# A change to a kernel

A Trainium2 kernel in raw Bass. Each change is traced through the code before it is run; then its result is given, and at the end why.

## The inputs

From the reference program:

~~~python
kernel_name = 'mk_xattn_seq_d1_seqx_r2_015b94'
~~~

The reference program's inputs, by name, type and shape:

~~~text
x: float32 [2, 2048, 640]
ctx_2048: float32 [2, 77, 1024]
L0_xattn_Wq: float32 [640, 640]
L0_xattn_Wk: float32 [640, 1024]
L0_xattn_Wv: float32 [640, 1024]
L0_xattn_Wk_ip: float32 [640, 1024]
L0_xattn_Wv_ip: float32 [640, 1024]
L0_xattn_Wo: float32 [640, 640]
L0_xattn_bo: float32 [640]
~~~

## The kernel

This version passes the check below. Parts that the changes do not touch are left out, as marked.

~~~python
import numpy as np
from contextlib import ExitStack
import concourse.bass as bass
from concourse import mybir
F32 = mybir.dt.float32
F32R = mybir.dt.float32r
F16 = mybir.dt.float16
ALU = mybir.AluOpType
ACT = mybir.ActivationFunctionType
AX_X = mybir.AxisListType.X
HEADS = 20
P = 128
TB = 512
def xattn_kernel(nc, x, ctx, wq, wk, wv, wo, bo, out):
    NB, _, G, _ = x.shape
    C = G * P
    HG = HEADS // G
    D = C // HEADS
    CC = ctx.shape[1]
    BL = ctx.shape[2]
    B = 2
    L = BL // B
    BPB = NB // B
    NU = NB * G
    TT = TB // P
    SCALE = float(D) ** -0.5
    TINY = 1e-30
    WARM_UP = 8
    RS = 3
    KR = 3 * D + 1
    def exists(t):
        return not isinstance(t, int) or 0 <= t < NB
    def shift(t, g, n):
        return t + (g + n) // G, (g + n) % G
    def nth(t, g):
        return t * G + g
    def slot_uses(t, g):
        return t * len(range(g % RS, G, RS)) + g // RS + 1
    def slot_before(t, g):
        back = next(n for n in range(1, 2 * G) if (g - n) % G % RS == g % RS)
        return shift(t, g, -back)
    def out_tiles(t, g):
        if isinstance(t, int):
            if (t, g) == (NB - 1, G - 2):
                return [(NB - 2, G - 3), (NB - 2, G - 2)]
            if (t, g) == (NB - 1, G - 1):
                return [(NB - 2, G - 1)]
            if t >= NB or (t, g) < (1, 1):
                return []
        return [(t - 1, g - 1) if g >= 1 else (t - 2, G - 1)]
    def filling(t, g):
        return isinstance(t, int) and t * G + g <= G
    def value_group(t, g):
        return (nth(t, g) + 1,) if isinstance(t, int) and -1 <= nth(t, g) < G - 1 else ()
    def query_group(t, g):
        return (nth(t, g) + 3,) if isinstance(t, int) and -2 <= nth(t, g) < G - 3 else ()
    def wo_chunks(t, g):
        return {0: (0, 1), G - 1: ()}.get(g, (g + 1,)) if isinstance(t, int) and t == 0 else ()
    def is_last(t):
        return isinstance(t, int) and t == NB - 1
    def x_split_at(t, g):
        if g != 3 or (isinstance(t, int) and not 1 <= t < NB - 1):
            return None
        return t + 1
    def attn_split_at(t, g):
        if isinstance(t, int) and (t, g) == (NB - 1, G - 1):
            return NB - 1, (0, 1, 2)
        if isinstance(t, int) and t == NB:
            return NB - 1, (3, 4) if g == 0 else ()
        return (t - 1, range(G)) if g == 0 and exists(t - 1) else (t, ())
    def run(engine, step, first, end):
        for g in (G - 2, G - 1):
            step(-1, g)
        for t in range(first):
            for g in range(G):
                step(t, g)
        with engine.Fori(first, end) as t:
            for g in range(G):
                step(t, g)
        for t in range(end, NB):
            for g in range(G):
                step(t, g)
        step(NB, 0)
    LOOP = (2, NB - 2)
    LOOP_PE = (BPB + 1, NB - 1)
    DVE_CHUNKS, POOL_CHUNKS = (1, 3), (0, 2, 4)
    DVE_HEADS, POOL_HEADS = (0,), (1, 2, 3)
    TOP_ACT, TOP_DVE = (0, 1, 2), (3,)
    with ExitStack() as stack:
        def sb(name, shape, dt, into=stack):
            return into.enter_context(nc.sbuf_tensor(name, shape, dt))
        def sem(name):
            return stack.enter_context(nc.semaphore(name))
        def sems(name, n):
            return [sem(f"{name}{i}") for i in range(n)]
        wq_hi = sb("wq_hi", [P, G, C], F32R)
        with ExitStack() as start_up:
            wq_sb = sb("wq_sb", [P, G, C], F32, start_up)
        wq_lo = sb("wq_lo", [P, G, C], F32R)
        wo_hi = sb("wo_hi", [P, G, C], F32R)
        with ExitStack() as start_up:
            wo_sb = sb("wo_sb", [P, G, C], F32, start_up)
        wo_lo = sb("wo_lo", [P, G, C], F32R)
        k_packed = sb("k_packed", [P, G, HG, BL], F32R)
        k_diag = sb("k_diag", [P, G, B, HG * L], F32R)
        v_hi = sb("v_hi", [L, B, C], F16)
        v_lo = sb("v_lo", [L, B, C], F16)
        v_scale = sb("v_scale", [P, G], F32)
        v_inv = sb("v_inv", [P, G], F32)
        bias = sb("bias", [P, G], F32)
        ident = sb("ident", [P, P], F32)
        ones = sb("ones", [L, D], F16)
# ... lines 113 to 115 left out
        q_hi = sb("q_hi", [P, RS, TB], F32R)
        q_lo = sb("q_lo", [P, RS, TB], F32R)
        q_packed = sb("q_packed", [P, RS, HG, TB], F32R)
# ... lines 119 to 122 left out
            k_hi = sb("k_hi", [P, G, BL], F32R, start_up)
            k_lo = sb("k_lo", [P, G, BL], F32R, start_up)
# ... lines 125 to 137 left out
        def bank(name):
            return stack.enter_context(nc.psum_tensor(name, [P, 512], F32))
        ps_q, ps_o, ps_pv, ps_den = bank("ps_q"), bank("ps_o"), bank("ps_pv"), bank("ps_den")
        ps_s = [bank("ps_s0"), bank("ps_s1")]
# ... lines 142 to 146 left out
        def out_bank(t, k):
            if is_last(t):
                return ps_last[k]
            return ps_q if isinstance(t, int) and (t, k) == (NB - 2, G - 2) else ps_o
        bias_in, ctx_in = sem("bias_in"), sems("ctx_in", CC // 2)
        wq_in, wo_in, x_in = sems("wq_in", G), sems("wo_in", G), sems("x_in", G)
        wk_in, wv_in = sems("wk_in", CC), sems("wv_in", G)
        kpack_in, ktop_done, kmid_done = sem("kpack_in"), sem("ktop_done"), sem("kmid_done")
        wq_hi_done, wq_lo_done = sem("wq_hi_done"), sem("wq_lo_done")
        wo_hi_done, wo_lo_done = sem("wo_hi_done"), sem("wo_lo_done")
        warm_ready = sem("warm_ready")
        zero_done, const_done = sem("zero_done"), sem("const_done")
        kproj_done, khi_done, klo_done, diag_done = sem("kproj_done"), sem("khi_done"), sem("klo_done"), sem("diag_done")
        vproj_done, vscale_done, vT_done = sem("vproj_done"), sem("vscale_done"), sem("vT_done")
        vtr_done, vhi_done, vlo_done = sem("vtr_done"), sem("vhi_done"), sem("vlo_done")
        xhi_done, xlo_dve, xlo_pool = sem("xhi_done"), sem("xlo_dve"), sem("xlo_pool")
        q_chunks, qhi_done, qlo_done = sem("q_chunks"), sem("qhi_done"), sem("qlo_done")
        qtop_act, qtop_dve = sem("qtop_act"), sem("qtop_dve")
        pack_in = sems("pack_in", RS)
        PACK = 16 * (2 * HG + 1)
        ms_done, max_done, mT_done, mT_copied = sem("ms_done"), sem("max_done"), sem("mT_done"), sem("mT_copied")
        s_done, pf_done, phi_done = sem("s_done"), sem("pf_done"), sem("phi_done")
        plo_dve, plo_pool = sem("plo_dve"), sem("plo_pool")
        pv_done, rden_done, norm_done = sem("pv_done"), sem("rden_done"), sem("norm_done")
        ahi_done, alo_dve, alo_pool = sem("ahi_done"), sem("alo_dve"), sem("alo_pool")
        o_chunks, outs_done = sem("o_chunks"), sem("outs_done")
        res_in, out_in = sems("res_in", RS), sems("out_in", RS)
        last_done, last_in = sem("last_done"), sem("last_in")
        block = stack.enter_context(nc.Block())
        @block.sync
        def _(sp):
            def load_x(t, chunks):
                for c in chunks:
                    if exists(t - 1):
                        sp.wait_ge(q_chunks, G * nth(t - 1, 0) + c + 1)
                    sp.dma_start(x_f[:, c, :], x[t, :, c, :]).then_inc(x_in[c], 16)
            for c in range(CC):
                if c % 2 == 0:
                    sp.dma_start(ctx_sb[:, c:c + 2, :], ctx[:, c:c + 2, :]).then_inc(ctx_in[c // 2], 16)
                sp.dma_start(wk_sb[:, c, :], wk[:, c, :]).then_inc(wk_in[c], 16)
            for g in range(G):
                sp.dma_start(wq_sb[:, g, :], wq[:, g, :]).then_inc(wq_in[g], 16)
                if g == 0:
                    load_x(0, range(G))
                    sp.dma_start(bias[:, :], bo).then_inc(bias_in, 16)
                sp.dma_start(wv_sb[:, g, :], wv[:, g, :]).then_inc(wv_in[g], 16)
            sp.wait_ge(klo_done, G)
            for i in range(HG):
                sp.dma_start(k_packed[2 * D:3 * D, :, i, :].bitcast(F32),
                             k_lo[D * i:D * (i + 1), :, :].bitcast(F32)).then_inc(kpack_in, 16)
            def load_max(t, g):
                sp.wait_ge(mT_copied, nth(t, g) + 1)
                sp.dma_start(q_packed[3 * D:KR, g % RS, :, :].bitcast(F32).rearrange("o i (a c) -> o (i a) c", c=P),
                             mxT[:, g % RS, :].bitcast(F32)).then_inc(pack_in[g % RS], 16)
            def pack_q(t, g):
                for row, src, done in ((2 * D, q_hi, qhi_done), (D, q_lo, qlo_done)):
                    sp.wait_ge(done, nth(t, g) + 1)
                    for i in range(HG):
                        sp.dma_start(q_packed[row:row + D, g % RS, i, :].bitcast(F32),
                                     src[D * i:D * (i + 1), g % RS, :].bitcast(F32)).then_inc(pack_in[g % RS], 16)
            def step(t, g):
                if exists(shift(t, g, 1)[0]):
                    load_max(*shift(t, g, 1))
                xt = t + 2 if g == G - 1 else t + 1
                if exists(xt) and not (isinstance(xt, int) and xt == 0):
                    early = isinstance(xt, int) and xt == 1
                    load_x(xt, ({G - 1: (0, 1), 0: (2, 3), 1: (4,)} if early else
                                {G - 1: (0,), 0: (1,), 1: (2,), 2: (3, 4)}).get(g, ()))
                for c in wo_chunks(t, g):
                    sp.dma_start(wo_sb[:, c, :], wo[:, c, :]).then_inc(wo_in[c], 16)
                if exists(shift(t, g, 2)[0]):
                    pack_q(*shift(t, g, 2))
            run(sp, step, *LOOP)
        @block.gpsimd
        def _(pool):
            nc.gpsimd.memset(k_diag[:, :, :, :].bitcast(F32), 0.0).then_inc(const_done, 1)
            pool.wait_ge(const_done, 1)
            nc.gpsimd.memset(k_packed[3 * D:KR, :, :, :].bitcast(F32), -1.0).then_inc(const_done, 1)
            pool.wait_ge(const_done, 2)
            nc.gpsimd.memset(ones[:, :], 1.0).then_inc(const_done, 1)
            pool.wait_ge(const_done, 3)
            nc.gpsimd.memset(ident[:, :], 0.0).then_inc(zero_done, 1)
            pool.wait_ge(zero_done, 1)
            nc.gpsimd.affine_select(out=ident[:, :], in_=ident[:, :], compare_op=ALU.not_equal, fill=1.0,
                                    base=0, pattern=[[-1, P]], channel_multiplier=1).then_inc(const_done, 1)
            def x_low(t, chunks):
                for c in chunks:
                    pool.wait_ge(xhi_done, G * t + c + 1)
                    nc.gpsimd.tensor_tensor(x_lo[:, c, :], x_f[:, c, :], x_hi[:, c, :].bitcast(F32),
                                            ALU.subtract).then_inc(xlo_pool, 1)
            def p_low(t, g, i):
                pool.wait_ge(phi_done, HG * nth(t, g) + i + 1)
                pool.wait_ge(pf_done, HG * nth(t, g) + i + 1)
                if exists(shift(t, g, -1)[0]):
                    pool.wait_ge(pv_done, nth(t, g))
                nc.gpsimd.tensor_tensor(p_lo[:, i, :], p_f[:, i, :], p_hi[:, i, :],
                                        ALU.subtract).then_inc(plo_pool, 1)
            def attn_low(t, chunks):
                for c in chunks:
                    pool.wait_ge(ahi_done, G * t + c + 1)
                    nc.gpsimd.tensor_tensor(attn_lo[:, c, :], attn[:, c, :], attn_hi[:, c, :].bitcast(F32),
                                            ALU.subtract).then_inc(alo_pool, 1)
            x_low(0, POOL_CHUNKS)
            for i in range(HG):
                pool.wait_ge(khi_done, G)
                if i >= 1:
                    pool.wait_ge(ktop_done, i)
                nc.gpsimd.tensor_copy(k_packed[0:D, :, i, :],
                                      k_hi[D * i:D * (i + 1), :, :].bitcast(F32)).then_inc(ktop_done, 1)
            def wo_low(c):
                pool.wait_ge(wo_hi_done, c + 1)
                nc.gpsimd.tensor_tensor(wo_lo[:, c, :], wo_sb[:, c, :], wo_hi[:, c, :].bitcast(F32),
                                        ALU.subtract).then_inc(wo_lo_done, 1)
            def step(t, g):
                xt, (at, chunks) = x_split_at(t, g), attn_split_at(t, g)
                mine = [c for c in POOL_CHUNKS if c in chunks]
                if xt is not None:
                    x_low(xt, POOL_CHUNKS[:2])
                if exists(t):
                    p_low(t, g, 1)
                if xt is not None:
                    x_low(xt, POOL_CHUNKS[2:])
                attn_low(at, mine[:1])
                if exists(t):
                    p_low(t, g, 2)
                    p_low(t, g, 3)
                attn_low(at, mine[1:])
                if isinstance(t, int) and (t, g) == (0, 2):
                    x_low(1, POOL_CHUNKS)
                for c in wo_chunks(*shift(t, g, -1)):
                    wo_low(c)
            run(pool, step, *LOOP)
        @block.scalar
        def _(act):
            def x_high(t, chunks):
                for c in chunks:
                    act.wait_ge(x_in[c], 16 * (t + 1))
                    if exists(t - 1):
                        act.wait_ge(q_chunks, G * nth(t - 1, G - 1) + c + 1)
                    nc.scalar.copy(x_hi[:, c, :], x_f[:, c, :]).then_inc(xhi_done, 1)
            def start_k():
                for g in range(G):
                    act.wait_ge(kproj_done, g + 1)
                    nc.scalar.copy(k_hi[:, g, :], ps_k[g][:, 0:BL]).then_inc(khi_done, 1)
            def diagonal_k(b, heads):
                act.wait_ge(const_done, 1)
                act.wait_ge(khi_done, G)
                for i in heads:
                    rows = slice(D * i, D * (i + 1))
                    nc.scalar.copy(k_diag[rows, :, b, L * i:L * (i + 1)],
                                   k_hi[rows, :, L * b:L * (b + 1)].bitcast(F32)).then_inc(diag_done, 1)
            def w_high(w_in, w_sb, w_hi, done, chunks):
                for c in chunks:
                    act.wait_ge(w_in[c], 16)
                    nc.scalar.copy(w_hi[:, c, :], w_sb[:, c, :]).then_inc(done, 1)
            def v_high(g):
                act.wait_ge(vtr_done, B * (g + 1))
                nc.scalar.copy(v_hi[:, :, P * g:P * (g + 1)],
                               ps_vt.rearrange("l (b c) -> l b c", b=B)).then_inc(vhi_done, 1)
            def q_high(t, g):
                act.wait_ge(q_chunks, G * (nth(t, g) + 1))
                if exists(slot_before(t, g)[0]):
                    act.wait_ge(s_done, HG * (nth(*slot_before(t, g)) + 1))
                nc.scalar.copy(q_hi[:, g % RS, :], ps_q[:, :]).then_inc(qhi_done, 1)
            def q_top(t, g):
                act.wait_ge(qhi_done, nth(t, g) + 1)
                for i in TOP_ACT:
                    nc.scalar.copy(q_packed[0:D, g % RS, i, :],
                                   q_hi[D * i:D * (i + 1), g % RS, :].bitcast(F32)).then_inc(qtop_act, 1)
            def attn_high(t, chunks):
                for c in chunks:
                    act.wait_ge(norm_done, G * t + c + 1)
                    if exists(t - 1):
                        act.wait_ge(o_chunks, G * nth(t - 1, G - 1) + c + 1)
                    nc.scalar.copy(attn_hi[:, c, :], attn[:, c, :]).then_inc(ahi_done, 1)
            def exponentials(t, g, i):
                act.wait_ge(s_done, HG * nth(t, g) + i + 1)
                if exists(shift(t, g, -1)[0]):
                    if i in DVE_HEADS:
                        act.wait_ge(plo_dve, len(DVE_HEADS) * (nth(t, g) - 1) + DVE_HEADS.index(i) + 1)
                    else:
                        act.wait_ge(plo_pool, len(POOL_HEADS) * (nth(t, g) - 1) + POOL_HEADS.index(i) + 1)
                nc.scalar.activation(p_f[:, i, :], ps_s[i % 2][0:L, :], ACT.Exp,
                                     scale=SCALE).then_inc(pf_done, 1)
                if exists(shift(t, g, -1)[0]):
                    act.wait_ge(pv_done, nth(t, g))
                nc.scalar.activation(p_hi[:, i, :], ps_s[i % 2][0:L, :], ACT.Exp,
                                     scale=SCALE).then_inc(phi_done, 1)
            def copy_max(t, g):
                act.wait_ge(mT_done, nth(t, g) + 1)
                if exists(slot_before(t, g)[0]):
                    act.wait_ge(s_done, HG * (nth(*slot_before(t, g)) + 1))
                nc.scalar.copy(mxT[:, g % RS, :], ps_mT).then_inc(mT_copied, 1)
            def load_residual(t, k):
                if is_last(t):
                    return
                if exists(slot_before(t, k)[0]):
                    act.wait_ge(outs_done, nth(*slot_before(t, k)) + 1)
                act.dma_start(x_res[:, k % RS, :], x[t, :, k, :]).then_inc(res_in[k % RS], 16)
            def store(t, k):
                act.wait_ge(outs_done, nth(t, k) + 1)
                if is_last(t):
                    act.dma_start(out[t, k], x_f[:, k, :]).then_inc(last_in, 16)
                    return
                act.dma_start(out[t, k], out_sb[:, k % RS, :]).then_inc(out_in[k % RS], 16)
            w_high(wq_in, wq_sb, wq_hi, wq_hi_done, (0,))
            x_high(0, range(G))
            start_k()
            diagonal_k(0, range(HG))
            def step(t, g):
                xt, (at, chunks) = x_split_at(t, g), attn_split_at(t, g)
                if xt is not None:
                    x_high(xt, range(0, 3))
                if exists(t):
                    exponentials(t, g, 0)
                    exponentials(t, g, 1)
                for tile in out_tiles(*shift(t, g, -1)):
                    store(*tile)
                if xt is not None:
                    x_high(xt, range(3, G))
                attn_high(at, [c for c in (0, 1) if c in chunks])
                if exists(t):
                    exponentials(t, g, 2)
                for v in value_group(t, g):
                    v_high(v)
                if exists(shift(t, g, 1)[0]):
                    copy_max(*shift(t, g, 1))
                if exists(t):
                    exponentials(t, g, 3)
                attn_high(at, [c for c in (2, 3) if c in chunks])
                if exists(shift(t, g, 1)[0]):
                    q_top(*shift(t, g, 1))
                for tile in out_tiles(*shift(t, g, 1)):
                    load_residual(*tile)
                attn_high(at, [c for c in (4,) if c in chunks])
                if exists(shift(t, g, 2)[0]):
                    q_high(*shift(t, g, 2))
                if isinstance(t, int) and (t, g) == (0, 2):
                    x_high(1, range(G))
                w_high(wq_in, wq_sb, wq_hi, wq_hi_done, query_group(t, g))
                if isinstance(t, int) and (t, g) == (-1, G - 2):
                    for i in range(HG):
                        nc.scalar.copy(k_packed[D:2 * D, :, i, :],
                                       k_hi[D * i:D * (i + 1), :, :].bitcast(F32)).then_inc(kmid_done, 1)
                if isinstance(t, int) and t == 0 and g <= 1:
                    diagonal_k(1, range(HG // 2 * g, HG // 2 * (g + 1)))
                w_high(wo_in, wo_sb, wo_hi, wo_hi_done, wo_chunks(*shift(t, g, -1)))
            run(act, step, *LOOP)
            for k in range(G):
                store(NB - 1, k)
            for i in range(RS):
                act.wait_ge(out_in[i], 16 * (NB - 1) * len(range(i, G, RS)))
            act.wait_ge(last_in, 16 * G)
        @block.vector
        def _(dve):
            def start_k():
                for g in range(G):
                    dve.wait_ge(khi_done, g + 1)
                    nc.vector.tensor_tensor(k_lo[:, g, :], ps_k[g][:, 0:BL], k_hi[:, g, :].bitcast(F32),
                                            ALU.subtract).then_inc(klo_done, 1)
            def wq_low(chunks):
                for c in chunks:
                    dve.wait_ge(wq_hi_done, c + 1)
                    nc.vector.tensor_tensor(wq_lo[:, c, :], wq_sb[:, c, :],
                                            wq_hi[:, c, :].bitcast(F32), ALU.subtract).then_inc(wq_lo_done, 1)
            def scale_v(g):
                dve.wait_ge(vproj_done, g + 1)
                nc.vector.tensor_reduce(v_scale[:, g:g + 1], ps_v, AX_X, ALU.max,
                                        apply_absolute_value=True).then_inc(vscale_done, 1)
                dve.wait_ge(vscale_done, 3 * g + 1)
                nc.vector.tensor_scalar(v_scale[:, g:g + 1], v_scale[:, g:g + 1], TINY, None,
                                        ALU.max).then_inc(vscale_done, 1)
                dve.wait_ge(vscale_done, 3 * g + 2)
                nc.vector.reciprocal(v_inv[:, g:g + 1], v_scale[:, g:g + 1]).then_inc(vscale_done, 1)
                dve.wait_ge(vscale_done, 3 * g + 3)
                nc.vector.tensor_scalar(vT[:, :], ps_v, v_inv[:, g:g + 1], None, ALU.mult).then_inc(vT_done, 1)
            def v_low(g):
                dve.wait_ge(vhi_done, g + 1)
                nc.vector.tensor_tensor(v_lo[:, :, P * g:P * (g + 1)], ps_vt.rearrange("l (b c) -> l b c", b=B),
                                        v_hi[:, :, P * g:P * (g + 1)], ALU.subtract).then_inc(vlo_done, 1)
            def x_low(t, chunks):
                for c in chunks:
                    dve.wait_ge(xhi_done, G * t + c + 1)
                    nc.vector.tensor_tensor(x_lo[:, c, :], x_f[:, c, :], x_hi[:, c, :].bitcast(F32),
                                            ALU.subtract).then_inc(xlo_dve, 1)
            def q_low(t, g):
                dve.wait_ge(qhi_done, nth(t, g) + 1)
                nc.vector.tensor_tensor(q_lo[:, g % RS, :], ps_q[:, :], q_hi[:, g % RS, :].bitcast(F32),
                                        ALU.subtract).then_inc(qlo_done, 1)
            def q_top(t, g):
                dve.wait_ge(qhi_done, nth(t, g) + 1)
                for i in TOP_DVE:
                    nc.vector.tensor_copy(q_packed[0:D, g % RS, i, :],
                                          q_hi[D * i:D * (i + 1), g % RS, :].bitcast(F32)).then_inc(qtop_dve, 1)
            def reduce_max(t, g, tt):
                dve.wait_ge(ms_done, TT * nth(t, g) + tt + 1)
                if exists(slot_before(t, g)[0]):
                    dve.wait_ge(mT_done, nth(*slot_before(t, g)) + 1)
                nc.vector.tensor_reduce(mx[:, g % RS, :, tt],
                                        ps_m[tt % 2][:, 0:HG * L].rearrange("p (h k) -> p h k", k=L),
                                        AX_X, ALU.max).then_inc(max_done, 1)
            def p_low(t, g, i):
                dve.wait_ge(phi_done, HG * nth(t, g) + i + 1)
                dve.wait_ge(pf_done, HG * nth(t, g) + i + 1)
                nc.vector.tensor_tensor(p_lo[:, i, :], p_f[:, i, :], p_hi[:, i, :],
                                        ALU.subtract).then_inc(plo_dve, 1)
            def invert_den(t, g, half):
                cols = slice(TB // 2 * half, TB // 2 * (half + 1))
                dve.wait_ge(pv_done, nth(t, g) + 1)
                nc.vector.reciprocal(rden[:, cols], ps_den[:, cols]).then_inc(rden_done, 1)
            def normalise(t, g):
                dve.wait_ge(rden_done, 2 * (nth(t, g) + 1))
                if exists(t - 1):
                    if g in DVE_CHUNKS:
                        dve.wait_ge(alo_dve, len(DVE_CHUNKS) * (t - 1) + DVE_CHUNKS.index(g) + 1)
                    else:
                        dve.wait_ge(alo_pool, len(POOL_CHUNKS) * (t - 1) + POOL_CHUNKS.index(g) + 1)
                nc.vector.scalar_tensor_tensor(attn[:, g, :], ps_pv[:, :], v_scale[:, g:g + 1], rden[:, :],
                                               ALU.mult, ALU.mult).then_inc(norm_done, 1)
            def attn_low(t, c):
                dve.wait_ge(ahi_done, G * t + c + 1)
                nc.vector.tensor_tensor(attn_lo[:, c, :], attn[:, c, :], attn_hi[:, c, :].bitcast(F32),
                                        ALU.subtract).then_inc(alo_dve, 1)
            def finish_out(t, k):
                if is_last(t):
                    dve.wait_ge(last_done, k + 1)
                    nc.vector.scalar_tensor_tensor(x_f[:, k, :], out_bank(t, k)[:, :], bias[:, k:k + 1],
                                                   x_f[:, k, :], ALU.add, ALU.add).then_inc(outs_done, 1)
                    return
                dve.wait_ge(o_chunks, G * (nth(t, k) + 1))
                dve.wait_ge(res_in[k % RS], 16 * slot_uses(t, k))
                if exists(slot_before(t, k)[0]):
                    dve.wait_ge(out_in[k % RS], 16 * slot_uses(*slot_before(t, k)))
                nc.vector.scalar_tensor_tensor(out_sb[:, k % RS, :], out_bank(t, k)[:, :], bias[:, k:k + 1],
                                               x_res[:, k % RS, :], ALU.add, ALU.add).then_inc(outs_done, 1)
            nc.vector.memset(v_hi[:, 0, 0:TB], 1.0).then_inc(warm_ready, 1)
            wq_low((0,))
            x_low(0, DVE_CHUNKS)
            start_k()
            dve.wait_ge(bias_in, 16)
            def step(t, g):
                xt, (at, chunks) = x_split_at(t, g), attn_split_at(t, g)
                last_t, last_g = shift(t, g, -1)
                if isinstance(t, int) and t == NB:
                    attn_low(at, 3)
                if xt is not None:
                    x_low(xt, DVE_CHUNKS[:1])
                for v in value_group(t, g):
                    scale_v(v)
                if exists(shift(t, g, 1)[0]):
                    reduce_max(*shift(t, g, 1), 0)
                    reduce_max(*shift(t, g, 1), 1)
                if exists(t):
                    p_low(t, g, 0)
                if exists(shift(t, g, 1)[0]):
                    reduce_max(*shift(t, g, 1), 2)
                    reduce_max(*shift(t, g, 1), 3)
                if xt is not None:
                    x_low(xt, DVE_CHUNKS[1:])
                if exists(last_t):
                    invert_den(last_t, last_g, 0)
                for v in value_group(t, g):
                    v_low(v)
                if exists(last_t):
                    invert_den(last_t, last_g, 1)
                    normalise(last_t, last_g)
                if exists(shift(t, g, 1)[0]):
                    q_top(*shift(t, g, 1))
                for tile in out_tiles(t, g):
                    finish_out(*tile)
                if 1 in chunks:
                    attn_low(at, 1)
                if exists(shift(t, g, 2)[0]):
                    q_low(*shift(t, g, 2))
                if 1 in chunks and 3 in chunks:
                    attn_low(at, 3)
                wq_low(query_group(t, g))
                if isinstance(t, int) and (t, g) == (0, 2):
                    x_low(1, DVE_CHUNKS)
# ... lines 526 to 529 left out
        def _(pe):
            def warm_up():
                pe.wait_ge(warm_ready, 1)
                for _ in range(WARM_UP):
                    nc.tensor.matmul(ps_q[:, :], v_hi[:, 0, 0:P], v_hi[:, 0, 0:TB], start=True, stop=True)
            def start_k():
                for c in range(CC):
                    pe.wait_ge(ctx_in[c // 2], 16)
                    pe.wait_ge(wk_in[c], 16)
                    for g in range(G):
                        last = nc.tensor.matmul(ps_k[g][:, 0:BL], wk_sb[:, c, P * g:P * (g + 1)], ctx_sb[:, c, :],
                                                start=(c == 0), stop=(c == CC - 1))
                        if c == CC - 1:
                            last.then_inc(kproj_done, 1)
            def project_v(g):
                if g == 0:
                    pe.wait_ge(klo_done, G)
                else:
                    pe.wait_ge(vlo_done, g)
                pe.wait_ge(wv_in[g], 16)
                for c in range(CC):
                    last = nc.tensor.matmul(ps_v, wv_sb[:, g, P * c:P * (c + 1)], ctx_sb[:, c, :],
                                            start=(c == 0), stop=(c == CC - 1))
                last.then_inc(vproj_done, 1)
            def transpose_v(g):
                pe.wait_ge(const_done, 4)
                pe.wait_ge(vT_done, g + 1)
                for b in range(B):
                    nc.tensor.transpose(ps_vt[:, P * b:P * (b + 1)], vT[:, L * b:L * (b + 1)],
                                        ident[:, :]).then_inc(vtr_done, 1)
            def project(ps, w_hi, w_lo, a_hi, a_lo, k, chunks, ready, done):
                for c in chunks:
                    ready(c)
                    for n, (w, a) in enumerate(((w_hi, a_hi), (w_lo, a_hi), (w_hi, a_lo))):
                        last = nc.tensor.matmul(ps[:, :], w[:, k, P * c:P * (c + 1)], a[:, c, :],
                                                start=(c == 0 and n == 0), stop=(c == G - 1 and n == 2))
                    last.then_inc(done, 1)
            def wait_chunk(hi, lo_dve, lo_pool, t, c):
                pe.wait_ge(hi, G * t + c + 1)
                if c in DVE_CHUNKS:
                    pe.wait_ge(lo_dve, len(DVE_CHUNKS) * t + DVE_CHUNKS.index(c) + 1)
                else:
                    pe.wait_ge(lo_pool, len(POOL_CHUNKS) * t + POOL_CHUNKS.index(c) + 1)
            def project_q(t, g, chunks):
                def ready(c):
                    if isinstance(t, int) and t == 0 and c == 0:
                        pe.wait_ge(wq_hi_done, g + 1)
                        pe.wait_ge(wq_lo_done, g + 1)
                    if g == 0:
                        wait_chunk(xhi_done, xlo_dve, xlo_pool, t, c)
                if 0 in chunks and exists(shift(t, g, -1)[0]):
                    pe.wait_ge(qlo_done, nth(t, g))
                project(ps_q, wq_hi, wq_lo, x_hi, x_lo, g, chunks, ready, q_chunks)
            def max_scores(t, g, tt, b):
                if tt == 0:
                    pe.wait_ge(qhi_done, nth(t, g) + 1)
                if tt >= 2:
                    pe.wait_ge(max_done, TT * nth(t, g) + tt - 1)
                elif exists(shift(t, g, -1)[0]):
                    pe.wait_ge(max_done, TT * (nth(t, g) - 1) + tt + 3)
                    pe.wait_ge(mT_copied, nth(t, g))
                nc.tensor.matmul(ps_m[tt % 2][:, 0:HG * L], q_hi[:, g % RS, P * tt:P * (tt + 1)],
                                 k_diag[:, g, b, :], start=True, stop=True).then_inc(ms_done, 1)
            def transpose_max(t, g):
                pe.wait_ge(max_done, TT * (nth(t, g) + 1))
                nc.tensor.transpose(ps_mT, mx[:, g % RS, :, :].rearrange("p i t -> p (i t)"),
                                    ident[:, :]).then_inc(mT_done, 1)
            def scores(t, g, i, b):
                if i == 0:
                    pe.wait_ge(pack_in[g % RS], PACK * slot_uses(t, g))
                    pe.wait_ge(qtop_act, len(TOP_ACT) * (nth(t, g) + 1))
                    pe.wait_ge(qtop_dve, len(TOP_DVE) * (nth(t, g) + 1))
                if i >= 2 or exists(shift(t, g, -1)[0]):
                    pe.wait_ge(phi_done, HG * nth(t, g) + i - 1)
                nc.tensor.matmul(ps_s[i % 2][0:L, :], k_packed[0:KR, g, i, L * b:L * (b + 1)],
                                 q_packed[0:KR, g % RS, i, :], start=True, stop=True).then_inc(s_done, 1)
            def values(t, g, b):
                def attend(v, p, **flags):
                    for i in range(HG):
                        nc.tensor.matmul(ps_pv[D * i:D * (i + 1), :], v[:, b, P * g + D * i:P * g + D * (i + 1)],
                                         p[:, i, :], tile_position=(0, D * i), **flags)
                def add_up(p, **flags):
                    for i in range(HG):
                        last = nc.tensor.matmul(ps_den[D * i:D * (i + 1), :], ones[:, :], p[:, i, :],
                                                tile_position=(0, D * i), **flags)
                    return last
                pe.wait_ge(phi_done, HG * (nth(t, g) + 1))
                if exists(shift(t, g, -1)[0]):
                    pe.wait_ge(norm_done, nth(t, g))
                attend(v_hi, p_hi, start=True, stop=False)
                attend(v_lo, p_hi, start=False, stop=False)
                add_up(p_hi, start=True, stop=False)
                pe.wait_ge(plo_dve, len(DVE_HEADS) * (nth(t, g) + 1))
                pe.wait_ge(plo_pool, len(POOL_HEADS) * (nth(t, g) + 1))
                attend(v_hi, p_lo, start=False, stop=True)
                add_up(p_lo, start=False, stop=True).then_inc(pv_done, 1)
            def project_out(t, k, chunks):
                def ready(c):
                    if k == 0:
                        wait_chunk(ahi_done, alo_dve, alo_pool, t, c)
                if chunks[0] == 0 and out_bank(t, k) is ps_q:
                    pe.wait_ge(qlo_done, NU)
                elif chunks[0] == 0 and exists(shift(t, k, -1)[0]):
                    pe.wait_ge(outs_done, nth(t, k))
                project(out_bank(t, k), wo_hi, wo_lo, attn_hi, attn_lo, k, chunks, ready, o_chunks)
# ... lines 635 to 653 left out
            def batch(t):
                return t // BPB if isinstance(t, int) else B - 1
            def fill(t, g):
# ... lines 657 to 662 left out
                if (t, g) == (-1, G - 1):
                    pe.wait_ge(diag_done, HG)
                    pe.wait_ge(klo_done, G)
                for v in value_group(t, g):
                    project_v(v)
                if value_group(t, g):
                    max_scores(max_t, max_g, 0, batch(max_t))
                    max_scores(max_t, max_g, 1, batch(max_t))
                if (t, g) == (0, 0):
                    pe.wait_ge(kpack_in, 16 * HG)
                    pe.wait_ge(kmid_done, HG)
                    pe.wait_ge(ktop_done, HG)
                if exists(t):
                    scores(t, g, 0, batch(t))
                    scores(t, g, 1, batch(t))
                if exists(last_t):
                    pe.wait_ge(vlo_done, nth(t, g))
                    values(last_t, last_g, batch(last_t))
# ... lines 681 to 696 left out
            def step(t, g):
                max_t, max_g = shift(t, g, 1)
                last_t, last_g = shift(t, g, -1)
                tiles = out_tiles(t, g)
                if filling(t, g):
                    fill(t, g)
                    return
                if isinstance(t, int) and (t, g) == (1, 1):
                    pe.wait_ge(wo_hi_done, G)
                    pe.wait_ge(wo_lo_done, G)
                    pe.wait_ge(diag_done, HG * B)
                values(last_t, last_g, batch(last_t))
                if exists(t):
                    scores(t, g, 0, batch(t))
                    scores(t, g, 1, batch(t))
                if exists(max_t):
                    max_scores(max_t, max_g, 0, batch(max_t))
                    max_scores(max_t, max_g, 1, batch(max_t))
                if tiles:
                    project_out(*tiles[0], (0, 1))
                if exists(max_t):
                    max_scores(max_t, max_g, 2, batch(max_t))
                    max_scores(max_t, max_g, 3, batch(max_t))
                if exists(t):
                    scores(t, g, 2, batch(t))
                if tiles:
                    project_out(*tiles[0], (2, 3))
                if exists(t):
                    scores(t, g, 3, batch(t))
                if exists(max_t):
                    transpose_max(max_t, max_g)
                if tiles:
                    project_out(*tiles[0], (4,))
                if exists(shift(t, g, 2)[0]):
                    project_q(*shift(t, g, 2), range(G))
                for tile in tiles[1:]:
                    project_out(*tile, range(G))
                if isinstance(t, int) and (t, g) == (NB - 1, G - 1):
                    last_tiles(0)
                if isinstance(t, int) and t == NB:
                    for c in range(1, G):
                        last_tiles(c)
            run(pe, step, *LOOP_PE)
def kernel(x, ctx_2048, L0_xattn_Wq, L0_xattn_Wk, L0_xattn_Wv, L0_xattn_Wk_ip, L0_xattn_Wv_ip, L0_xattn_Wo,
# ... lines 741 to 743 left out
    Bn, S, C = x.shape
    _, L, CC = ctx_2048.shape
    G = C // P
    NB = Bn * S // TB
    def w_layout(w):
        w = np.asarray(w)
        return np.ascontiguousarray(w.reshape(w.shape[0], -1, P).transpose(2, 1, 0))
    def by_group(w):
        w = w_layout(w)
        return np.ascontiguousarray(w.reshape(P, -1, G, P).transpose(0, 2, 1, 3).reshape(P, G, -1))
    arrays = {
        "x": np.ascontiguousarray(np.asarray(x).reshape(NB, TB, G, P).transpose(0, 3, 2, 1)),
        "ctx": w_layout(np.asarray(ctx_2048).reshape(Bn * L, CC)),
        "wq": by_group(L0_xattn_Wq),
        "wk": w_layout(L0_xattn_Wk),
        "wv": by_group(L0_xattn_Wv),
        "wo": by_group(L0_xattn_Wo),
        "bo": np.ascontiguousarray(np.asarray(L0_xattn_bo).reshape(G, P).T),
    }
    nc = bacc.Bacc("TRN2", target_bir_lowering=False, num_devices=1)
    aps = [nc.dram_tensor(f"in_{n}", a.shape, mybir.dt.from_np(a.dtype), kind="ExternalInput").ap()
           for n, a in arrays.items()]
    out = nc.dram_tensor("out", (NB, G, P, TB), F32, kind="ExternalOutput").ap()
# ... lines 767 to 771 left out
~~~

## The check

Each version is built for the chip and then run in the instruction-level simulator with its race detector on. The run must end, and the outputs must be finite and agree with the reference within bounds. A version can fail by a data race, a semaphore race, a deadlock, NaN or inf, wrong values, a read of memory that it has not written, or a refusal by the build. The simulator fills memory that was never written with NaN and refuses most reads of bytes that still belong to an earlier tile.

## Change 1, to the kernel above

~~~diff
--- before.py
+++ after.py
@@ -85,7 +85,6 @@
     LOOP_PE = (BPB + 1, NB - 1)
     DVE_CHUNKS, POOL_CHUNKS = (1, 3), (0, 2, 4)
     DVE_HEADS, POOL_HEADS = (0,), (1, 2, 3)
-    TOP_ACT, TOP_DVE = (0, 1, 2), (3,)
     with ExitStack() as stack:
         def sb(name, shape, dt, into=stack):
             return into.enter_context(nc.sbuf_tensor(name, shape, dt))
@@ -101,7 +100,8 @@
         with ExitStack() as start_up:
             wo_sb = sb("wo_sb", [P, G, C], F32, start_up)
         wo_lo = sb("wo_lo", [P, G, C], F32R)
-        k_packed = sb("k_packed", [P, G, HG, BL], F32R)
+        k_packed = sb("k_packed", [P, HG, G, BL], F32R)
+        head_mask = sb("head_mask", [P, HG], F32)
         k_diag = sb("k_diag", [P, G, B, HG * L], F32R)
         v_hi = sb("v_hi", [L, B, C], F16)
         v_lo = sb("v_lo", [L, B, C], F16)
@@ -151,19 +151,18 @@
         bias_in, ctx_in = sem("bias_in"), sems("ctx_in", CC // 2)
         wq_in, wo_in, x_in = sems("wq_in", G), sems("wo_in", G), sems("x_in", G)
         wk_in, wv_in = sems("wk_in", CC), sems("wv_in", G)
-        kpack_in, ktop_done, kmid_done = sem("kpack_in"), sem("ktop_done"), sem("kmid_done")
+        kpack_in = sem("kpack_in")
         wq_hi_done, wq_lo_done = sem("wq_hi_done"), sem("wq_lo_done")
         wo_hi_done, wo_lo_done = sem("wo_hi_done"), sem("wo_lo_done")
         warm_ready = sem("warm_ready")
-        zero_done, const_done = sem("zero_done"), sem("const_done")
+        zero_done, ident_done, mask_done, const_done = sem("zero_done"), sem("ident_done"), sem("mask_done"), sem("const_done")
         kproj_done, khi_done, klo_done, diag_done = sem("kproj_done"), sem("khi_done"), sem("klo_done"), sem("diag_done")
         vproj_done, vscale_done, vT_done = sem("vproj_done"), sem("vscale_done"), sem("vT_done")
         vtr_done, vhi_done, vlo_done = sem("vtr_done"), sem("vhi_done"), sem("vlo_done")
         xhi_done, xlo_dve, xlo_pool = sem("xhi_done"), sem("xlo_dve"), sem("xlo_pool")
         q_chunks, qhi_done, qlo_done = sem("q_chunks"), sem("qhi_done"), sem("qlo_done")
-        qtop_act, qtop_dve = sem("qtop_act"), sem("qtop_dve")
         pack_in = sems("pack_in", RS)
-        PACK = 16 * (2 * HG + 1)
+        PACK = 16 * (3 + 1)
         ms_done, max_done, mT_done, mT_copied = sem("ms_done"), sem("max_done"), sem("mT_done"), sem("mT_copied")
         s_done, pf_done, phi_done = sem("s_done"), sem("pf_done"), sem("phi_done")
         plo_dve, plo_pool = sem("plo_dve"), sem("plo_pool")
@@ -190,20 +189,21 @@
                     load_x(0, range(G))
                     sp.dma_start(bias[:, :], bo).then_inc(bias_in, 16)
                 sp.dma_start(wv_sb[:, g, :], wv[:, g, :]).then_inc(wv_in[g], 16)
-            sp.wait_ge(klo_done, G)
-            for i in range(HG):
-                sp.dma_start(k_packed[2 * D:3 * D, :, i, :].bitcast(F32),
-                             k_lo[D * i:D * (i + 1), :, :].bitcast(F32)).then_inc(kpack_in, 16)
+            for rows, src, done in (((0, D), k_hi, khi_done), ((2 * D,), k_lo, klo_done)):
+                sp.wait_ge(done, G)
+                for row in rows:
+                    sp.dma_start(k_packed[row:row + D, :, :, :].bitcast(F32),
+                                 src[:, :, :].bitcast(F32)).then_inc(kpack_in, 16)
             def load_max(t, g):
                 sp.wait_ge(mT_copied, nth(t, g) + 1)
                 sp.dma_start(q_packed[3 * D:KR, g % RS, :, :].bitcast(F32).rearrange("o i (a c) -> o (i a) c", c=P),
                              mxT[:, g % RS, :].bitcast(F32)).then_inc(pack_in[g % RS], 16)
             def pack_q(t, g):
-                for row, src, done in ((2 * D, q_hi, qhi_done), (D, q_lo, qlo_done)):
+                for rows, src, done in (((2 * D, 0), q_hi, qhi_done), ((D,), q_lo, qlo_done)):
                     sp.wait_ge(done, nth(t, g) + 1)
-                    for i in range(HG):
-                        sp.dma_start(q_packed[row:row + D, g % RS, i, :].bitcast(F32),
-                                     src[D * i:D * (i + 1), g % RS, :].bitcast(F32)).then_inc(pack_in[g % RS], 16)
+                    for row in rows:
+                        sp.dma_start(q_packed[row:row + D, g % RS, :, :].bitcast(F32),
+                                     src[:, g % RS, :].bitcast(F32)).then_inc(pack_in[g % RS], 16)
             def step(t, g):
                 if exists(shift(t, g, 1)[0]):
                     load_max(*shift(t, g, 1))
@@ -219,16 +219,14 @@
             run(sp, step, *LOOP)
         @block.gpsimd
         def _(pool):
-            nc.gpsimd.memset(k_diag[:, :, :, :].bitcast(F32), 0.0).then_inc(const_done, 1)
-            pool.wait_ge(const_done, 1)
-            nc.gpsimd.memset(k_packed[3 * D:KR, :, :, :].bitcast(F32), -1.0).then_inc(const_done, 1)
-            pool.wait_ge(const_done, 2)
-            nc.gpsimd.memset(ones[:, :], 1.0).then_inc(const_done, 1)
-            pool.wait_ge(const_done, 3)
             nc.gpsimd.memset(ident[:, :], 0.0).then_inc(zero_done, 1)
             pool.wait_ge(zero_done, 1)
             nc.gpsimd.affine_select(out=ident[:, :], in_=ident[:, :], compare_op=ALU.not_equal, fill=1.0,
-                                    base=0, pattern=[[-1, P]], channel_multiplier=1).then_inc(const_done, 1)
+                                    base=0, pattern=[[-1, P]], channel_multiplier=1).then_inc(ident_done, 1)
+            pool.wait_ge(ident_done, 1)
+            nc.gpsimd.memset(k_packed[3 * D:KR, :, :, :].bitcast(F32), -1.0).then_inc(const_done, 1)
+            pool.wait_ge(const_done, 1)
+            nc.gpsimd.memset(ones[:, :], 1.0).then_inc(const_done, 1)
             def x_low(t, chunks):
                 for c in chunks:
                     pool.wait_ge(xhi_done, G * t + c + 1)
@@ -247,12 +245,6 @@
                     nc.gpsimd.tensor_tensor(attn_lo[:, c, :], attn[:, c, :], attn_hi[:, c, :].bitcast(F32),
                                             ALU.subtract).then_inc(alo_pool, 1)
             x_low(0, POOL_CHUNKS)
-            for i in range(HG):
-                pool.wait_ge(khi_done, G)
-                if i >= 1:
-                    pool.wait_ge(ktop_done, i)
-                nc.gpsimd.tensor_copy(k_packed[0:D, :, i, :],
-                                      k_hi[D * i:D * (i + 1), :, :].bitcast(F32)).then_inc(ktop_done, 1)
             def wo_low(c):
                 pool.wait_ge(wo_hi_done, c + 1)
                 nc.gpsimd.tensor_tensor(wo_lo[:, c, :], wo_sb[:, c, :], wo_hi[:, c, :].bitcast(F32),
@@ -289,12 +281,12 @@
                     act.wait_ge(kproj_done, g + 1)
                     nc.scalar.copy(k_hi[:, g, :], ps_k[g][:, 0:BL]).then_inc(khi_done, 1)
             def diagonal_k(b, heads):
-                act.wait_ge(const_done, 1)
+                act.wait_ge(mask_done, 1)
                 act.wait_ge(khi_done, G)
                 for i in heads:
-                    rows = slice(D * i, D * (i + 1))
-                    nc.scalar.copy(k_diag[rows, :, b, L * i:L * (i + 1)],
-                                   k_hi[rows, :, L * b:L * (b + 1)].bitcast(F32)).then_inc(diag_done, 1)
+                    nc.scalar.mul(k_diag[:, :, b, L * i:L * (i + 1)],
+                                  k_hi[:, :, L * b:L * (b + 1)].bitcast(F32),
+                                  head_mask[:, i:i + 1]).then_inc(diag_done, 1)
             def w_high(w_in, w_sb, w_hi, done, chunks):
                 for c in chunks:
                     act.wait_ge(w_in[c], 16)
@@ -308,11 +300,6 @@
                 if exists(slot_before(t, g)[0]):
                     act.wait_ge(s_done, HG * (nth(*slot_before(t, g)) + 1))
                 nc.scalar.copy(q_hi[:, g % RS, :], ps_q[:, :]).then_inc(qhi_done, 1)
-            def q_top(t, g):
-                act.wait_ge(qhi_done, nth(t, g) + 1)
-                for i in TOP_ACT:
-                    nc.scalar.copy(q_packed[0:D, g % RS, i, :],
-                                   q_hi[D * i:D * (i + 1), g % RS, :].bitcast(F32)).then_inc(qtop_act, 1)
             def attn_high(t, chunks):
                 for c in chunks:
                     act.wait_ge(norm_done, G * t + c + 1)
@@ -374,8 +361,6 @@
                 if exists(t):
                     exponentials(t, g, 3)
                 attn_high(at, [c for c in (2, 3) if c in chunks])
-                if exists(shift(t, g, 1)[0]):
-                    q_top(*shift(t, g, 1))
                 for tile in out_tiles(*shift(t, g, 1)):
                     load_residual(*tile)
                 attn_high(at, [c for c in (4,) if c in chunks])
@@ -384,10 +369,6 @@
                 if isinstance(t, int) and (t, g) == (0, 2):
                     x_high(1, range(G))
                 w_high(wq_in, wq_sb, wq_hi, wq_hi_done, query_group(t, g))
-                if isinstance(t, int) and (t, g) == (-1, G - 2):
-                    for i in range(HG):
-                        nc.scalar.copy(k_packed[D:2 * D, :, i, :],
-                                       k_hi[D * i:D * (i + 1), :, :].bitcast(F32)).then_inc(kmid_done, 1)
                 if isinstance(t, int) and t == 0 and g <= 1:
                     diagonal_k(1, range(HG // 2 * g, HG // 2 * (g + 1)))
                 w_high(wo_in, wo_sb, wo_hi, wo_hi_done, wo_chunks(*shift(t, g, -1)))
@@ -433,11 +414,6 @@
                 dve.wait_ge(qhi_done, nth(t, g) + 1)
                 nc.vector.tensor_tensor(q_lo[:, g % RS, :], ps_q[:, :], q_hi[:, g % RS, :].bitcast(F32),
                                         ALU.subtract).then_inc(qlo_done, 1)
-            def q_top(t, g):
-                dve.wait_ge(qhi_done, nth(t, g) + 1)
-                for i in TOP_DVE:
-                    nc.vector.tensor_copy(q_packed[0:D, g % RS, i, :],
-                                          q_hi[D * i:D * (i + 1), g % RS, :].bitcast(F32)).then_inc(qtop_dve, 1)
             def reduce_max(t, g, tt):
                 dve.wait_ge(ms_done, TT * nth(t, g) + tt + 1)
                 if exists(slot_before(t, g)[0]):
@@ -480,6 +456,9 @@
                 nc.vector.scalar_tensor_tensor(out_sb[:, k % RS, :], out_bank(t, k)[:, :], bias[:, k:k + 1],
                                                x_res[:, k % RS, :], ALU.add, ALU.add).then_inc(outs_done, 1)
             nc.vector.memset(v_hi[:, 0, 0:TB], 1.0).then_inc(warm_ready, 1)
+            dve.wait_ge(ident_done, 1)
+            nc.vector.tensor_reduce(head_mask[:, :], ident[:, :].rearrange("p (d i) -> p i d", i=HG),
+                                    AX_X, ALU.max).then_inc(mask_done, 1)
             wq_low((0,))
             x_low(0, DVE_CHUNKS)
             start_k()
@@ -510,8 +489,6 @@
                 if exists(last_t):
                     invert_den(last_t, last_g, 1)
                     normalise(last_t, last_g)
-                if exists(shift(t, g, 1)[0]):
-                    q_top(*shift(t, g, 1))
                 for tile in out_tiles(t, g):
                     finish_out(*tile)
                 if 1 in chunks:
@@ -552,7 +529,7 @@
                                             start=(c == 0), stop=(c == CC - 1))
                 last.then_inc(vproj_done, 1)
             def transpose_v(g):
-                pe.wait_ge(const_done, 4)
+                pe.wait_ge(ident_done, 1)
                 pe.wait_ge(vT_done, g + 1)
                 for b in range(B):
                     nc.tensor.transpose(ps_vt[:, P * b:P * (b + 1)], vT[:, L * b:L * (b + 1)],
@@ -597,11 +574,9 @@
             def scores(t, g, i, b):
                 if i == 0:
                     pe.wait_ge(pack_in[g % RS], PACK * slot_uses(t, g))
-                    pe.wait_ge(qtop_act, len(TOP_ACT) * (nth(t, g) + 1))
-                    pe.wait_ge(qtop_dve, len(TOP_DVE) * (nth(t, g) + 1))
                 if i >= 2 or exists(shift(t, g, -1)[0]):
                     pe.wait_ge(phi_done, HG * nth(t, g) + i - 1)
-                nc.tensor.matmul(ps_s[i % 2][0:L, :], k_packed[0:KR, g, i, L * b:L * (b + 1)],
+                nc.tensor.matmul(ps_s[i % 2][0:L, :], k_packed[0:KR, i, g, L * b:L * (b + 1)],
                                  q_packed[0:KR, g % RS, i, :], start=True, stop=True).then_inc(s_done, 1)
             def values(t, g, b):
                 def attend(v, p, **flags):
@@ -669,9 +644,8 @@
                     max_scores(max_t, max_g, 0, batch(max_t))
                     max_scores(max_t, max_g, 1, batch(max_t))
                 if (t, g) == (0, 0):
-                    pe.wait_ge(kpack_in, 16 * HG)
-                    pe.wait_ge(kmid_done, HG)
-                    pe.wait_ge(ktop_done, HG)
+                    pe.wait_ge(kpack_in, 16 * 3)
+                    pe.wait_ge(const_done, 2)
                 if exists(t):
                     scores(t, g, 0, batch(t))
                     scores(t, g, 1, batch(t))
@@ -748,14 +722,17 @@
     def w_layout(w):
         w = np.asarray(w)
         return np.ascontiguousarray(w.reshape(w.shape[0], -1, P).transpose(2, 1, 0))
+    def heads_inside(w):
+        w = np.asarray(w)
+        return w.reshape(G, P * HEADS // C, C // HEADS, -1).transpose(0, 2, 1, 3).reshape(w.shape)
     def by_group(w):
         w = w_layout(w)
         return np.ascontiguousarray(w.reshape(P, -1, G, P).transpose(0, 2, 1, 3).reshape(P, G, -1))
     arrays = {
         "x": np.ascontiguousarray(np.asarray(x).reshape(NB, TB, G, P).transpose(0, 3, 2, 1)),
         "ctx": w_layout(np.asarray(ctx_2048).reshape(Bn * L, CC)),
-        "wq": by_group(L0_xattn_Wq),
-        "wk": w_layout(L0_xattn_Wk),
+        "wq": by_group(heads_inside(L0_xattn_Wq)),
+        "wk": w_layout(heads_inside(L0_xattn_Wk)),
         "wv": by_group(L0_xattn_Wv),
         "wo": by_group(L0_xattn_Wo),
         "bo": np.ascontiguousarray(np.asarray(L0_xattn_bo).reshape(G, P).T),
~~~

### Trace

1. The hunks in order.
 - TOP_ACT/TOP_DVE are removed.
 - k_packed becomes [P, HG, G, BL]; head_mask [P, HG] F32 is new.
 - ktop_done, kmid_done, qtop_act and qtop_dve are removed; ident_done and mask_done are new; PACK goes from 144 to 64.
 - SP: three whole-tile K DMAs; pack_q becomes three whole-tile DMAs.
 - Pool: the k_diag memset and the ktop copies go; ident is built first.
 - ACT: diagonal_k becomes a masked multiply; q_top and the kmid copies go.
 - DVE: head_mask reduce added, q_top removed.
 - PE: waits changed, k_packed index order swapped.
 - Host: heads_inside permutes the rows of Wq and Wk.

2. Host permutation. The code's 20 heads and the five chunks that it names (0 to 4) give G = 5, C = 640, HG = 4, D = 32, KR = 97. `w.reshape(G, P * HEADS // C, C // HEADS, -1).transpose(0, 2, 1, 3)` uses 128·20/640 = 4, so row order becomes g, d, i. Partition p of a projected group is p = 4d + i. Q and K receive the same permutation. V and Wo do not; values slices `P * g + D * i` and writes `ps_pv[D * i:...]`, which is still head-contiguous. Consistent.

3. Mask. `ident[:, :].rearrange("p (d i) -> p i d", i=HG)` reduced by max over d gives mask[p, i] = 1 exactly where p = 4d + i for some d, so p mod 4 = i. This matches step 2. Its in and out are SBUF on VectorE and reduce along the free axis: legal. It waits `ident_done` 1, the affine_select's own increment.

4. Who now zeroes k_diag? The memset is gone. `nc.scalar.mul(k_diag[:, :, b, L * i:L * (i + 1)], ...)` covers all 128 partitions, all G, and columns L·i for i = 0..3, so a full b half is written by four calls. b = 0: diagonal_k(0, range(4)). b = 1: i = 0, 1 at (0,0) and i = 2, 3 at (0,1). PE waits diag_done 4 at (-1, 4) and 8 at (1,1). Off-head entries are k_hi·0 = 0 with k_hi finite, and head entries are k_hi·1, exact. No unwritten byte remains, and writes to b = 1 are disjoint from early reads of b = 0.

5. Operand of the multiply: a [P, 1] AP on ScalarE. The Trainium skill's ScalarE page states that scale may be a [128,1] per-partition pointer operand, so the engine form is legal. It is read after `act.wait_ge(mask_done, 1)`.

6. Start-up cycle? Pool's first two instructions need nothing; they give ident_done. DVE passes its wait and gives mask_done. ACT reaches diagonal_k after w_high, x_high and start_k, which need only loads and PE's K projection. SP issues every start-up load before `sp.wait_ge(done, G)` on khi_done, so khi_done does not wait on a stalled SP. klo_done comes from DVE start_k, after wq_low((0,)) and x_low(0), both fed by ACT. No cycle.

7. K DMAs. Destination rows 0:32, 32:64 and 64:96, each [32, 4, 5, BL]; source [128, 5, BL]. Flat order: destination (d, i, g, l), source ((d i), g, l). Equal counts and equal order. The new [P, HG, G, BL] layout is what makes i precede g. Could one side step partitions in a later dim? As written, each side has partitions only in dim 0: 32 on one, 128 on the other. The Trainium skill's DMA page chooses engines from the slowest dim of each access pattern separately, which allows the two to differ; here both divide by 16. load_max already pairs [1,16,128] with [16,128]. A rewriting of the source into (32, 4) would break that page's partition rule, but no printed line does it.

8. K products. Rows 0 and D hold k_hi, row 2D holds k_lo; q_packed has q_hi at 2D and 0, q_lo at D. The sum is khi·qhi + khi·qlo + klo·qhi, with row 96 = −1 times the maximum. PE waits `kpack_in, 16 * 3`, the full total, and `const_done, 2`, which covers the −1 row and ones. Memset partition 96 is disjoint from the DMAs. The matmul indexes `k_packed[0:KR, i, g, ...]`, matching the new shape.

9. pack_q. Per use of a slot: two q_hi DMAs, one q_lo DMA, one load_max = 4·16 = 64 = PACK. First use waits 64, second 128, and so on. Could a later use fill an earlier count? The next q_high on the slot waits `s_done` of all four heads of slot_before, and copy_max does likewise, so no later DMA on that semaphore is issued until PE has passed its wait. The last use has the same arithmetic. Order check: destination (d, i, c), source ((d i), c). Correct.

10. WAR on q_hi and q_lo now read by whole-tile DMAs. q_high of the next use waits s_done of slot_before, and that score followed the full pack_in count. q_low waits that qhi_done. q_packed rows 0:D, formerly written by q_top, inherit the same protection.

11. Do removed qtop waits leave some other hazard open? scores i = 0 overwrites ps_s[0]; it waits phi_done 4n − 1, which is the previous group's head 2 read. i = 1 waits 4n, head 3; i = 2, 3 wait this group's heads 0 and 1. ps_m waits max_done and mT_copied; ps_q waits qlo_done; ps_pv waits norm_done, and that DVE instruction follows rden. Each carries its own wait.

12. Removed const_done waits. transpose_v now waits ident_done. transpose_max waits max_done, which DVE issues after its own ident_done wait, so ident is ordered there too. ACT no longer needs const_done because the k_diag memset is gone.

13. k_hi and k_lo sit in a start_up stack, so later buffers may reuse their bytes; those lines are left out. New readers are two k_hi DMAs. ACT still reads k_hi at (0,1), after exponentials there waited on a score that PE issued after kpack_in 48. An overlay already held back past that ACT read is therefore past the DMAs too. head_mask adds 16 bytes per partition, after the wq and wo overlays, so those pairs are unaffected.

14. Weighing: counts, coverage, layout and waits agree. Parts of fill, last_tiles and kernel are unseen. The riskiest new access is the [128]-partition to [32, 4] DMA into q_packed, closed by the matching flat order and by `pe.wait_ge(pack_in[g % RS], PACK * slot_uses(t, g))`. The residual risk is a build refusal of that shape pair or of the AP scale. The version is expected to pass.

Verdict before the run: it passes the check (chance of passing: 85 in 100).

### Result

The version passed the check. It also gave the right result on a Trainium2 chip.

## Why change 1 passed

A near version failed with a data race:

~~~text
RaceCondition: Serialization hazard (Pool instruction with Q7 core 6 writing SBUF partitions 96-111 then Pool instruction with Q7 core 0 writing SBUF partitions 96-111): the earlier instruction is Pool instruction #7 and engine Pool is only synchronized with Pool instructions through #5 when the current instruction issues; two Q7 cores both reading, or both writing, the same 16 SBUF partitions at the same time can corrupt data and hang the Pool engine (seen on trn2 hardware). Make the Pool engine wait for the earlier instruction's completion before it issues the current one.
Earlier instruction:
[cut]
~~~

From that version to this one:

~~~diff
--- before.py
+++ after.py
@@ -224,4 +224,5 @@
             nc.gpsimd.affine_select(out=ident[:, :], in_=ident[:, :], compare_op=ALU.not_equal, fill=1.0,
                                     base=0, pattern=[[-1, P]], channel_multiplier=1).then_inc(ident_done, 1)
+            pool.wait_ge(ident_done, 1)
             nc.gpsimd.memset(k_packed[3 * D:KR, :, :, :].bitcast(F32), -1.0).then_inc(const_done, 1)
             pool.wait_ge(const_done, 1)
~~~

The place most likely to break is the reordered Pool start-up. `affine_select` over `ident[:, :]` starts at partition 0 and spans 128 partitions, so core 6 writes 96-111. The next Pool instruction, the memset of `k_packed[3 * D:KR, :, :, :]`, starts at partition 96 (D = 32, KR = 97). Pool cores are counted from the operand's start partition, so core 0 writes there. The tensors differ, but the 16-partition group is the same.

`pool.wait_ge(ident_done, 1)` makes Pool wait for the select to complete before that memset. The near version lacks only this line and failed with core 6, then core 0, both writing 96-111. Instruction #7 is likely the select; the cut message does not name it.

The deciding rule, that two cores must not write the same 16 partitions at once, comes from the message, which says it was seen on trn2. The Trainium skill's GPSIMD page adds that consecutive Pool instructions are no barrier between cores.

The earlier kernel had `pool.wait_ge(const_done, 1)` and `pool.wait_ge(const_done, 2)` on either side of the same memset. Here `pool.wait_ge(const_done, 1)` guards its far side, before `ones`. The near version on a chip: not run.

The trace in hindsight. The forecast was right, but no step examined the boundary that the near version broke. Step 1 noted "ident is built first" and step 6 used the select only for deadlock; step 8 compared the memset with the DMAs, not with the preceding Pool write. Steps 2 to 4 and 7 to 9 closed the layout, coverage and counts: 16·4 = 64 and 16·3 = 48 hold.

Step 6 is false in "Pool's first two instructions need nothing": the second follows `pool.wait_ge(zero_done, 1)`, met by the first, so its no-cycle finding stands.

Step 13 rested on left-out overlay lines, and step 7's `[16,128]` source for load_max on the unprinted shape of `mxT`. The result settles step 14's doubt about a build refusal.

To carry over. When Pool set-up instructions are reordered, compare the start partitions of each instruction with those of every earlier Pool instruction that Pool is not yet synchronized with: where a different core, counted from the start, reaches the same 16 partitions, both reading or both writing, look for a completion wait or an explicit drain between them even if the tensors differ.
